# A change to a kernel

A Trainium2 kernel in Tile for eight cores. Each change is traced through the code before it is run; then its result is given, and at the end why.

## The inputs

From the reference program:

~~~python
kernel_name = 'mk_sandwich_d1_jaxref_r4_c83c6a'
~~~

The reference program's inputs, by name, type and shape, before any split over the cores:

~~~text
L0_attn_x: bfloat16 [1, 4096, 512]
L0_attn_A_log: bfloat16 [512, 16]
L0_attn_D_skip: bfloat16 [512]
L0_attn_W_x: bfloat16 [512, 96]
L0_attn_W_dt: bfloat16 [64, 512]
L0_attn_b_dt: bfloat16 [512]
L0_ffn_gate_w: bfloat16 [512, 8]
L0_ffn_w1: bfloat16 [8, 512, 2048]
L0_ffn_b1: bfloat16 [8, 2048]
L0_ffn_w2: bfloat16 [8, 2048, 512]
L0_ffn_b2: bfloat16 [8, 512]
L0_ffn_wd: bfloat16 [8, 512, 32]
L0_ffn_wu: bfloat16 [8, 32, 512]
L0_ffn_sw1: bfloat16 [512, 2048]
L0_ffn_sb1: bfloat16 [2048]
L0_ffn_sw2: bfloat16 [2048, 512]
L0_ffn_sb2: bfloat16 [512]
L0_ffn_swd: bfloat16 [512, 32]
L0_ffn_swu: bfloat16 [32, 512]
~~~

## The kernel

This version passes the check below. Parts that the changes do not touch are left out, as marked.

~~~python
import bisect
import concourse.bass as bass
import concourse.tile as tile
from concourse import mybir
from concourse.kernels.custom_comms.mesh import tile_mesh_einops_device
F32 = mybir.dt.float32
F16 = mybir.dt.float16
BF16 = mybir.dt.bfloat16
U32 = mybir.dt.uint32
ACT = mybir.ActivationFunctionType
ALU = mybir.AluOpType
RG = [list(range(8))]
CORES = ("core_a", "core_b", "hbm")
PM = 320
CAP = 640.0
RW = 536
CH = [(0, 1024, 320), (1024, 1024, 320), (2048, 1024, 320), (3072, 1024, 320)]
NC = len(CH)
NBC = 5
UNITS = []
for _c in range(NC):
    if UNITS and sum(CH[_z][1] for _z in UNITS[-1]) + CH[_c][1] <= 1024:
        UNITS[-1].append(_c)
    else:
        UNITS.append([_c])
def blocks(n):
    return [(o, min(128, n - o)) for o in range(0, n, 128)]
class V:
    def __init__(self, make, pool=None):
        self.make, self.pool, self._t = make, pool, None
        self.acc = {}
        self.left = 0
        self.end = 0.0
        self.held = False
    @property
    def t(self):
        if self._t is None:
            self._t = self.make()
        return self._t
    def __getitem__(self, k):
        return self.t[k]
class Op:
    __slots__ = ("eng", "dur", "fn", "pr", "deps", "succ", "nleft", "ready", "vs", "grp", "table", "xfer", "lat", "bulk", "n", "end", "name", "gen", "coll", "behind")
LAT = 0.16
GATE = 0.5
SOON = 0.5
GRP0 = ""
BLOCK = 1.2
LATEF = (2, 3)
SHP = (112, 122, 129, 142)
STEPS = (1, 2, 1, 1)
WBULK = 1.0
BBULK = 2.0
class Sched:
    def __init__(self, caps):
        self.ops, self.caps = [], dict(caps)
        self.pr = 0.0
        self.grp = None
        self.gen = 0
    def reset(self):
        self.ops = []
        self.gen += 1
        self.grp = None
    def op(self, eng, dur, fn, r=(), w=(), pr=None, grp=None, table=None, xfer=None, lat=LAT, bulk=None, name="", after=(), coll=False, behind=None):
        o = Op()
        o.eng, o.dur, o.fn, o.lat, o.bulk, o.table, o.xfer, o.name = eng, dur, fn, lat, bulk, table, xfer, name
        o.pr = self.pr if pr is None else pr
        o.grp = self.grp if grp is None else grp
        o.gen, o.coll, o.behind = self.gen, coll, behind
        o.deps, o.succ, o.vs, o.n = set(after), [], [], len(self.ops)
        for keys, write in ((r, False), (w, True)):
            for k in keys:
                v, s = k if isinstance(k, tuple) else (k, None)
                if v not in o.vs:
                    o.vs.append(v)
                for s2, (wr, rd) in v.acc.items():
                    if s is None or s2 is None or s == s2:
                        if wr is not None:
                            o.deps.add(wr)
                        if write:
                            o.deps.update(rd)
        for keys, write in ((r, False), (w, True)):
            for k in keys:
                v, s = k if isinstance(k, tuple) else (k, None)
                if write:
                    if s is None:
                        v.acc.clear()
                    v.acc[s] = (o, [])
                else:
                    v.acc.setdefault(s, (None, []))[1].append(o)
        o.deps.discard(o)
        o.deps = {d for d in o.deps if d.gen == self.gen}
        for v in o.vs:
            v.left += 1
        for d in o.deps:
            d.succ.append(o)
        o.nleft, o.ready, o.end = len(o.deps), 0.0, 0.0
        self.ops.append(o)
        return o
    def run(self):
# ... lines 101 to 103 left out
        last = {}
        for o in self.ops:
            if o.grp and o.eng in ("DVE", "POOL", "ACT"):
                last[(o.eng, o.grp)] = last.get((o.eng, o.grp), 0) + 1
            if o.nleft == 0:
                avail[o.eng].append(o)
        active = {e: None for e in engs}
        slots = {p: [0.0] * n for p, n in self.caps.items()}
# ... lines 112 to 115 left out
        def vready(o, r):
            need = {}
            for v in o.vs:
                if v.pool is not None and not v.held:
                    need[v.pool] = need.get(v.pool, 0) + 1
            for p, n in need.items():
                if len(slots[p]) < n:
                    return None
                r = max(r, slots[p][n - 1])
            return r
        while done < len(self.ops):
            best = None
            for e in engs:
                cand = []
                for o in avail[e]:
# ... lines 131 to 143 left out
                    if o.coll:
                        r = max(r, ring - 0.5, dma - GATE if o.pr >= 2.5 else 0.0)
                    cand.append((r, o))
                if not cand:
                    continue
                t0 = max(free[e], min(r for r, _ in cand))
                def cost(o):
                    return o.pr + (1000.0 if e == "ACT" and o.pr >= 10 and o.table is not None and o.table != table else 0.0)
# ... lines 152 to 165 left out
            avail[e].remove(o)
            order.append((t0, o))
            dur = o.dur
            if e == "PE":
# ... lines 170 to 176 left out
            end = t0 + dur
            if o.xfer is not None:
                s = max(dma + 0.3, t0 + 0.85) if o.coll else max(dma, end + 0.6)
                dma = s + o.xfer
                end = dma
            o.end = end
# ... lines 183 to 203 left out
            for x in o.succ:
                x.ready = max(x.ready, end + o.lat)
                x.nleft -= 1
                if x.nleft == 0:
                    avail[x.eng].append(x)
            done += 1
        return order
# ... lines 211 to 223 left out
def kernel(tc, ins, outs):
    nc = tc.nc
    out = outs[0]
    I = {k.replace("L0_attn_", "").replace("L0_ffn_", ""): v for k, v in ins.items()}
    I["gate_w"] = ins["L0_ffn_gate_w"]
    x = ins["L0_attn_x"]
    pid = nc.partition_id()
    from contextlib import ExitStack
    with ExitStack() as ctx:
        ctx.enter_context(nc.allow_low_precision("fp16/bf16 matmul operands"))
        ctx.enter_context(nc.allow_non_contiguous_dma("small parameter loads"))
        cst = ctx.enter_context(tc.tile_pool(name="cst", bufs=1))
# ... lines 236 to 238 left out
        dram = ctx.enter_context(tc.tile_pool(name="dram", bufs=1, space=bass.MemoryType.DRAM))
        ctx.enter_context(tc.manual_schedule())
        caps = dict(mm=5, ms=2, yp=1, bc=5, dA=4, dB=4, h=4, ys=1, yr=1, xq=2, x1=3, row=1, xtT=3, gm=2, gat=1, sm=1000,
                    shT=1, saT=2, sh=2, oh=1, xgr=1, xg=1, hT=1, aT=1, yT=1, ye=3, cr=2, sh2=1, og=1, of=1, six=2, gs=2)
        S = Sched(caps)
        op = S.op
        def st_(shape, dt_, name):
            v = V(None)
            v._t = cst.tile(shape, dt_, name=name)
            return v
        def vt(pool, shape, dt_, name, cap, bufs=None):
            def make():
                return pool.tile(shape, dt_, name=name, **({} if bufs is None else {"bufs": bufs}))
            return V(make, cap)
        def smt(name, w, dt_=F32):
            caps.setdefault("sm_" + name, 3)
            S.caps.setdefault("sm_" + name, 3)
            return vt(sm, [128, w], dt_, name, "sm_" + name, 3)
# ... lines 257 to 271 left out
        swu = st_([128, 512], BF16, "swu")
        aTs = st_([128, PM], BF16, "aT")
        saT = st_([128, 128], BF16, "saT")
        ident = st_([128, 128], F16, "ident")
        nhalf = st_([128, 4], F32, "nhalf")
        ebase = st_([128, 8], F32, "ebase")
        aneg = st_([128, 8], F32, "aneg")
        ones = st_([128, 128], F16, "ones")
        tri = st_([128, 128], F16, "tri")
        iota1 = st_([128, 128], F16, "iota1")
        iota8 = st_([128, 8], F32, "iota8")
        zero = st_([128, 256], BF16, "zero")
        one8 = st_([128, 8], F32, "one8")
        sel = st_([128, 128], F16, "sel")
        ddg = st_([128, 128], F16, "ddg")
        uu = st_([128, NC, 8, 128], F16, "uu")
        dt = st_([128, 4096], F16, "dt")
        dtx = st_([128, 4096], F16, "dtx")
        state = st_([128, 8], F32, "state")
        tids = {t: st_([128, 8], F16, f"tid{t}") for t in sorted({c[1] // 8 for c in CH})}
        cmb = []
        xds = []
        for q in range(NC):
            if q < NC - 1:
                v = V(None)
                v._t = dram.tile([CH[q][1], 512], BF16, name=f"cmb{q}")
                cmb.append(v)
            v = V(None)
            v._t = dram.tile([CH[q][1], RW], F16, name=f"xd{q}")
            xds.append(v)
        cmbh = []
        for hf in range(2):
            v = V(None)
            v._t = dram.tile([CH[NC - 1][1], 256], BF16, name=f"cmbh{hf}")
            cmbh.append(v)
        def dv(shape, dt_, name):
            v = V(None)
            v._t = dram.tile(shape, dt_, name=name)
            return v
        x1d = [dv([CH[q][1] // 8, 512], F16, f"x1d{q}") for q in range(NC)]
        shd = [dv([CH[q][1] // 8, 512], F16, f"shd{q}") for q in range(NC)]
        nmd = [dv([CH[q][1] // 8, 1], F32, f"nmd{q}") for q in range(NC)]
        ovf = st_([128, 1], F32, "ovf")
        flg = st_([1, 16], F32, "flg")
        flr = st_([1, 8, 16], F32, "flr")
        fli = st_([1, 1], mybir.dt.int32, "fli")
        xpds = [dv([32, n, 8, 128], F16, f"xpd{n}") for n in (1, NC - 1)]
        sm = ctx.enter_context(tc.tile_pool(name="sm", bufs=1))
        wk = ctx.enter_context(tc.tile_pool(name="wk", bufs=1))
        scn = ctx.enter_context(tc.tile_pool(name="scn", bufs=1))
        xs = vt(scn, [128, 4, 512], BF16, "bc", "bc", NBC)
        u = vt(wk, [128, 4, 8, 2, 64], F16, "hT", "hT", 1)
        uT = vt(wk, [128, 4, 8, 128], F16, "og", "og", 1)
        xpT = vt(wk, [128, 512], F16, "of", "of", 1)
        dlf = lambda: w2[0:64, 0:8, :].bitcast(F16).rearrange("p r f -> p (r f)")
        dlv = V(None)
        dlv._t = w2._t
        def dma(eng, out_, in_, kb, r=(), w=(), bulk=None, pr=None, name="", after=()):
            op("SP", 0.5, lambda: nc.sync.dma_start(out=out_(), in_=in_()), r=r, w=w, xfer=kb / 330.0, lat=1.9, bulk=bulk, pr=pr, name=name, after=after)
        S.pr = 0
        for k in range(4):
            dma("SP", lambda k=k: xs[:, k, :], lambda k=k: x[0, bass.ds(pid * 128 + 1024 * k, 128), :], 128, w=[(xs, k)])
        dma("SP", lambda: wx[:], lambda: I["W_x"][:, :].rearrange("(c p) e -> p c e", p=64), 150, w=[wx])
        for k in range(4):
            dma("SP", lambda k=k: sw1[:, k, :], lambda k=k: I["sw1"][128 * k:128 * k + 128, :], 512, w=[(sw1, k)])
        for h in range(2):
            dma("SP", lambda h=h: al[64 * h:64 * h + 64, :], lambda h=h: I["A_log"][:, 8 * h:8 * h + 8], 10, w=[(al, h)])
            dma("SP", lambda h=h: wdt[:, h, :], lambda: I["W_dt"][:, :], 15, w=[(wdt, h)])
            dma("SP", lambda h=h: bdt[64 * h:64 * h + 64, :], lambda: I["b_dt"][:].unsqueeze(1), 10, w=[(bdt, h)])
        S.pr = 1
        dma("SP", lambda: dsk[:], lambda: I["D_skip"][:].unsqueeze(1), 10, w=[dsk])
        dma("SP", lambda: gw[:], lambda: I["gate_w"][:, :].rearrange("(k p) e -> p k e", p=128), 60, w=[gw])
        S.pr = 0
        op("POOL", 0.05, lambda: nc.gpsimd.memset(ident[:], 0.0), w=[ident])
        op("POOL", 0.3, lambda: nc.gpsimd.affine_select(out=ident[:], in_=ident[:], compare_op=ALU.not_equal, fill=1.0, base=0,
                                                        pattern=[[-1, 128]], channel_multiplier=1), r=[ident], w=[ident])
        op("POOL", 0.05, lambda: nc.gpsimd.memset(nhalf[:], -0.5), w=[nhalf])
        op("ACT", 0.1, lambda: nc.scalar.activation(out=aneg[:], in_=al[:], func=ACT.Exp), r=[al], w=[aneg], table="exp")
        def ln_stats(in_ap, rin, t, eps, tag):
            st = smt("st" + tag, 6)
            mv = smt("mv" + tag, 2)
            ve = smt("ve" + tag, 1)
            rr = smt("rr" + tag, 1)
            op("DVE", 0.6, lambda: nc.vector.bn_stats(out=st[0:t, :], in_=in_ap()), r=rin, w=[st])
            op("DVE", 0.07, lambda: nc.vector.bn_aggr(out=mv[0:t, :], in_=st[0:t, :]), r=[st], w=[mv])
            op("DVE", 0.07, lambda: nc.vector.tensor_scalar(out=ve[0:t, :], in0=mv[0:t, 1:2], scalar1=eps, scalar2=None, op0=ALU.add), r=[mv], w=[ve])
            op("POOL", 0.5, lambda: nc.gpsimd.tensor_tensor(out=rr[0:t, :], in0=ve[0:t, :], in1=nhalf[0:t, 0:1], op=ALU.pow), r=[ve, nhalf], w=[rr])
            return mv, rr
        def coll(out_, in_, xfer, stream, r, w, after=(), **kw):
            op("POOL", 0.25, lambda: tile_mesh_einops_device(tc, out_(), in_(), replica_groups=RG, stream=stream, **kw),
               r=r, w=w, xfer=xfer, lat=0.9, name=stream, coll=True, after=after)
        for k in range(NC):
            S.pr = 0 if k == 0 else 0.5 + 0.1 * k
# ... lines 365 to 372 left out
                def tra(k=k, g=g, pt=pt):
                    for i in range(4):
                        nc.tensor.transpose(pt[:, i, :], u[:, k, 4 * g + i, :, :].rearrange("p h d -> p (h d)"), ident[:])
# ... lines 376 to 380 left out
                def wxm(k=k, g=g, xpp=xpp):
                    for c in range(4 * g, 4 * g + 4):
                        nc.tensor.matmul(xpp[:], lhsT=wx[:, c, :], rhs=uT[0:64, k, c, :], start=(c == 0), stop=(c == 7))
# ... lines 384 to 396 left out
            if k == 0:
                first_x = S.ops[-1]
        uuf = lambda: uu[:].rearrange("p c r f -> p (c r f)")
        dt_mm = []
        S.pr = 2
        op("POOL", 0.05, lambda: nc.gpsimd.memset(ones[:], 1.0), w=[ones])
        op("POOL", 0.25, lambda: nc.gpsimd.affine_select(out=tri[:], in_=ones[:], compare_op=ALU.is_gt, fill=0.0, base=0,
                                                         pattern=[[1, 128]], channel_multiplier=-1), r=[ones], w=[tri])
        op("POOL", 0.35, lambda: nc.gpsimd.iota(iota1[:], pattern=[[1, 128]], base=1, channel_multiplier=0, allow_small_or_imprecise_dtypes=True), w=[iota1])
        op("POOL", 0.08, lambda: nc.gpsimd.iota(iota8[:], pattern=[[1, 8]], base=0, channel_multiplier=0, allow_small_or_imprecise_dtypes=True), w=[iota8])
        for t, v in tids.items():
            op("POOL", 0.08, lambda t=t, v=v: nc.gpsimd.iota(v[:], pattern=[[t, 8]], base=1, channel_multiplier=1, allow_small_or_imprecise_dtypes=True), w=[v])
        op("POOL", 0.25, lambda: nc.gpsimd.memset(zero[:], 0.0), w=[zero])
        op("POOL", 0.05, lambda: nc.gpsimd.memset(one8[:], 1.0), w=[one8])
        op("POOL", 0.05, lambda: nc.gpsimd.memset(ovf[:], 0.0), w=[ovf])
        op("POOL", 0.05, lambda: nc.gpsimd.memset(ebase[:], 2.718281828459045), w=[ebase])
        for h in range(2):
            op("DVE", 0.1, lambda h=h: nc.vector.tensor_add(out=sel[:, 64 * h:64 * h + 64], in0=ident[:, 0:64], in1=ident[:, 64:128]), r=[ident], w=[(sel, h)])
        op("POOL", 0.1, lambda: nc.gpsimd.memset(ddg[:], 0.0), w=[ddg])
        for z in (wd, swd):
            op("POOL", 0.1, lambda z=z: nc.gpsimd.memset(z[:, 128:224], 0.0), w=[(z, 1)], pr=90)
        for z in (wu, swu):
            op("POOL", 0.3, lambda z=z: nc.gpsimd.memset(z[:], 0.0), w=[z], pr=90)
        for z in (aTs, saT):
            op("POOL", 0.2, lambda z=z: nc.gpsimd.memset(z[:], 0.0), w=[z], pr=90)
            op("POOL", 0.2, lambda z=z: nc.gpsimd.memset(z[32:33, :], 1.0), r=[z], w=[z], pr=90)
        op("DVE", 0.1, lambda: nc.vector.tensor_scalar(out=ddg[0:64, 0:64], in0=ident[0:64, 0:64], scalar1=dsk[:, 0:1], scalar2=None, op0=ALU.mult), r=[ident, dsk, ddg], w=[ddg])
        op("DVE", 0.1, lambda: nc.vector.tensor_scalar(out=aneg[:], in0=aneg[:], scalar1=-1.0, scalar2=None, op0=ALU.mult), r=[aneg], w=[aneg])
        def make_dt(cs, after=()):
            for c in cs:
                S.pr = 3 + c if c < 2 else 96 + c / 10
                zp = vt(psm, [128, 512], F32, "mm", "mm")
                s = slice(512 * c, 512 * c + 512)
                op("PE", 0.42, lambda s=s, zp=zp: nc.tensor.matmul(zp[:], lhsT=wdt[:].rearrange("p a b -> p (a b)"), rhs=dlf()[:, s], start=True, stop=True),
                   r=[wdt, (dlv, c // 2)], w=[zp], after=after)
                dt_mm.append(S.ops[-1])
                op("ACT", 0.57, lambda s=s, zp=zp: nc.scalar.activation(out=dt[:, s], in_=zp[:], func=ACT.Softplus, bias=bdt[:, 0:1]),
                   r=[zp, bdt], w=[(dt, c)], table="softplus")
                op("DVE", 0.34, lambda s=s: nc.vector.tensor_mul(out=dtx[:, s], in0=dt[:, s], in1=uuf()[:, s]), r=[(dt, c), (uu, c // 2)], w=[(dtx, c)])
        def zero_fill(q):
            if q == NC - 1:
                for hf in range(2):
                    for z in range(0, CH[q][1], 512):
                        dma("SP", lambda hf=hf, z=z: cmbh[hf][z:z + 512, :].rearrange("(p r) d -> p r d", p=128),
                            lambda: zero[:].unsqueeze(1).to_broadcast([128, 4, 256]), 256, r=[zero], w=[(cmbh[hf], z)], bulk=0.5)
                return
            for z in range(0, CH[q][1], 256):
                n = min(256, CH[q][1] - z)
                dma("SP", lambda q=q, z=z, n=n: cmb[q][z:z + n, :].rearrange("(p r) (h d) -> p (r h) d", p=128, h=2),
                    lambda n=n: zero[:].unsqueeze(1).to_broadcast([128, n // 64, 256]), n, r=[zero], w=[(cmb[q], z)], bulk=0.5)
        for q in range(NC):
            S.pr = 97.5 if q == 0 else 100 + 10 * q - 1
            zero_fill(q)
        def scan(c):
            o, T, _ = CH[c]
            tb = range(o // 512, (o + T - 1) // 512 + 1)
            yp = vt(psy, [128, 8, 64], F32, "yp", "yp", 1)
            toks = lambda ap, z: ap.rearrange("p (s a f) -> p s a f", s=8, a=2)[:, :, z, :]
            hs_ = []
            for j in range(8):
                S.pr = 100 + 10 * c - 12 + j
                bc = vt(scn, [128, 2, 1024], F16, "bc", "bc", NBC)
                for hh in range(2):
                    dma("SP", lambda hh=hh, bc=bc: bc[64 * hh:64 * hh + 64, :, 0:T],
                        lambda hh=hh, j=j: xpds[min(c, 1)][:, max(c - 1, 0), :, :].rearrange("(b n) r f -> b n (r f)", b=2)[:, 8 * hh + j, :].partition_broadcast(64),
                        T / 4, r=[xpds[min(c, 1)]], w=[(bc, hh)], bulk=BBULK, name="bc")
                dA = vt(scn, [128, 1024], F32, "dA", "dA", 4)
                op("ACT", T / 1e3 + 0.05, lambda j=j, dA=dA: nc.scalar.activation(out=dA[:, 0:T], in_=dt[:, o:o + T], func=ACT.Exp, scale=aneg[:, j:j + 1]),
                   r=[aneg] + [(dt, b) for b in tb], w=[dA], table="exp", name="dA")
                last_exp[(c, j)] = S.ops[-1]
                dB = vt(scn, [128, 1024], F16, "dB", "dB", 4)
                e, en, d = ("DVE", nc.vector, T / 1920 + 0.06) if c == 0 and j < 2 else ("POOL", nc.gpsimd, T / 512 * 1.04)
                h = vt(scn, [128, 1024], F16, "h", "h", 4)
                hs_.append(h)
                steps = [(T // STEPS[c] * z, T // STEPS[c] * (z + 1)) for z in range(STEPS[c])]
                for z0, z1 in steps:
                    op(e, d * (z1 - z0) / T + 0.02, lambda bc=bc, dB=dB, en=en, z0=z0, z1=z1: en.tensor_mul(
                        out=dB[:, z0:z1], in0=dtx[:, o + z0:o + z1], in1=bc[:, 0, z0:z1]),
                       r=[(bc, 0), (bc, 1)] + [(dtx, b) for b in range((o + z0) // 512, (o + z1 - 1) // 512 + 1)], w=[(dB, z0)], name="dB")
                for z0, z1 in steps:
                    def init(j=j, h=h, z0=z0):
                        return h[:, z0 - 1:z0] if z0 else 0.0 if c == 0 else state[:, j:j + 1]
                    op("DVE", (z1 - z0) / 468 + 0.05, lambda h=h, dA=dA, dB=dB, z0=z0, z1=z1, init=init: nc.vector.tensor_tensor_scan(
                        out=h[:, z0:z1], data0=dA[:, z0:z1], data1=dB[:, z0:z1], initial=init(), op0=ALU.mult, op1=ALU.add),
                       r=[dA, (dB, z0)] + ([(state, j)] if c and not z0 else []) + ([(h, z0 - T // STEPS[c])] if z0 else []), w=[(h, z0)], name="scan")
                if c < NC - 1:
                    op("ACT", 0.2, lambda j=j, h=h: nc.scalar.copy(out=state[:, j:j + 1], in_=h[:, T - 1:T]), r=[h], w=[(state, j)])
# ... lines 484 to 487 left out
                def selmm(j=j):
                    for q in (j - 1, j):
                        for z in range(2):
                            nc.tensor.matmul(yp[64 * z:64 * z + 64, :, :], lhsT=sel[:, 0:64], rhs=toks(hs_[q][:, 0:T], z), start=(q == 0), stop=False)
                op("PE", 0.75, selmm, r=[sel, hs_[j - 1], h], w=[yp], pr=20, name="sel")
            def dmm():
                for z in range(2):
                    nc.tensor.matmul(yp[64 * z:64 * z + 64, :, :], lhsT=ddg[:, 0:64], rhs=toks(uuf()[:, o:o + T], z), start=False, stop=True)
            op("PE", 0.48, dmm, r=[ddg, (uu, c)], w=[yp], pr=20)
            ys = vt(wk, [128, 512], F16, "ys", "ys", 1)
# ... lines 498 to 509 left out
        def owner(c, yr):
# ... lines 511 to 514 left out
            xq = vt(wk, [128, 512], BF16, "xq", "xq", 2)
            dma("SP", lambda: xq[0:t, :], lambda: x[0, bass.ds(pid * t + o, t), :], T / 8, w=[xq], pr=100 + 10 * c - 12)
            yt = vt(pss, [128, 512], F16, "ms", "ms")
            def tr():
                for r in range(8):
                    for z in range(2):
                        q = slice(64 * z, 64 * z + 64)
                        nc.tensor.transpose(yt[q, 64 * r:64 * r + 64], yr[q, r, :], ident[q, q])
# ... lines 523 to 540 left out
            def tr2():
                for k in range(4):
                    nc.tensor.transpose(tp[:, k, 0:t], row[0:t, 128 * k:128 * k + 128], ident[0:t, 0:t])
# ... lines 544 to 553 left out
            def gmm():
                for k in range(4):
                    nc.tensor.matmul(lg[0:t, :], lhsT=xtT[:, k, uo_:uo_ + t], rhs=gw[:, k, :], start=(k == 0), stop=(k == 3))
# ... lines 557 to 565 left out
            coll(lambda: gat[0:t, :, :], lambda: row[0:t, 520:536], 0.3, f"gat{c}", [(row, 2), (row, 3)], [gat], repeat="R p f -> S p R f")
            gat_op = S.ops[-1]
            ex, ex2, es = smt("ex", 8), smt("ex2", 8), smt("es", 1)
            if c == 0:
# ... lines 570 to 573 left out
            else:
                op("DVE", 0.07, lambda: nc.vector.tensor_scalar(out=ex[0:t, :], in0=lgs[0:t, :], scalar1=vmax[0:t, 0:1], scalar2=None, op0=ALU.subtract),
                   r=[lgs, vmax], w=[ex])
                op("POOL", 1.6, lambda: nc.gpsimd.tensor_tensor(out=ex2[0:t, :], in0=ebase[0:t, :], in1=ex[0:t, :], op=ALU.pow), r=[ex, ebase], w=[ex2], behind=gat_op if gat_op.gen == S.gen else None)
                op("DVE", 0.08, lambda: nc.vector.reduce_sum(out=es[0:t, :], in_=ex2[0:t, :], axis=mybir.AxisListType.X), r=[ex2], w=[es])
            op("DVE", 0.07, lambda: nc.vector.reciprocal(out=es[0:t, :], in_=es[0:t, :]), r=[es], w=[es])
            op("DVE", 0.07, lambda: nc.vector.tensor_scalar(out=row[0:t, 512:520], in0=ex2[0:t, :], scalar1=es[0:t, 0:1], scalar2=5.0,
# ... lines 581 to 583 left out
            if c - 2 in folds and c in LATEF:
                folds[c - 2].behind = S.ops[-1]
            op("DVE", 0.07, lambda: nc.vector.scalar_tensor_tensor(out=nm1[0:t, :], in0=mv[0:t, 0:1], scalar=-1.0, in1=r[0:t, 0:1],
                                                                   op0=ALU.mult, op1=ALU.mult), r=[mv, r], w=[nm1], pr=80)
# ... lines 588 to 590 left out
        def shared(u_):
# ... lines 592 to 600 left out
                    def mm(f4=f4, g=g, hp=hp):
                        f = 4 * g + f4
                        for k in range(4):
                            nc.tensor.matmul(hp[:, f4, 0:t], lhsT=sw1[:, k, 128 * f:128 * f + 128], rhs=xtT[:, k, 0:t], start=(k == 0), stop=(k == 3))
# ... lines 605 to 612 left out
            def am():
                for k in range(4):
                    nc.tensor.matmul(ap_[:, 0:t], lhsT=swd[:, 32 * k:32 * k + 128], rhs=xtT[:, k, 0:t], start=(k == 0), stop=(k == 3))
# ... lines 616 to 618 left out
            for g in range(8):
                def mm2(g=g):
                    for f in range(2 * g, 2 * g + 2):
                        nc.tensor.matmul(sp[0:t, :], lhsT=hT[:, f, 0:t], rhs=sw2[:, f, :], start=(f == 0), stop=False)
                op("PE", 0.53, mm2, r=[(sw2, g)] + [(hT, f) for f in range(2 * g, 2 * g + 2)], w=[sp], name="sL2")
            op("PE", 0.27, lambda: nc.tensor.matmul(sp[0:t, :], lhsT=aT[:, 0:t], rhs=swu[:], start=False, stop=True), r=[aT, swu], w=[sp])
            sh = vt(wk, [128, 512], F16, "sh", "sh", 2)
            op("ACT", 0.5, lambda: nc.scalar.copy(out=sh[0:t, :], in_=sp[0:t, :]), r=[sp], w=[sh], name="sh")
# ... lines 627 to 637 left out
        def dispatch(c, gat):
# ... lines 639 to 641 left out
            m = smt("m16", 16, F16)
            op("DVE", 0.07, lambda: nc.vector.tensor_copy(out=m[0:t, 0:8], in_=gat[0:t, :, bass.ds(pid, 1)].squeeze(2)), r=[gat], w=[(m, 0)])
            op("DVE", 0.07, lambda: nc.vector.tensor_copy(out=m[0:t, 8:16], in_=gat[0:t, :, bass.ds(pid + 8, 1)].squeeze(2)), r=[gat], w=[(m, 1)])
            pp = vt(pss, [128, 32], F32, "ms", "ms")
            def mm():
                nc.tensor.matmul(pp[0:t, 0:16], lhsT=tri[0:t, 0:t], rhs=m[0:t, :], start=True, stop=True)
                nc.tensor.matmul(pp[:, 16:32], lhsT=ones[0:t, :], rhs=m[0:t, :], start=True, stop=True)
# ... lines 649 to 651 left out
            for k in range(2):
                if prev is None:
                    op("POOL", 0.04, lambda k=k: nc.gpsimd.memset(inc[:, 9 * k:9 * k + 1], 0.0), w=[(inc, 2 + k)])
                else:
                    op("DVE", 0.07, lambda k=k: nc.vector.tensor_copy(out=inc[:, 9 * k:9 * k + 1], in_=prev[:, 9 * k + 8:9 * k + 9]), r=[prev], w=[(inc, 2 + k)])
# ... lines 657 to 684 left out
        def slots_of(c, key, mk8, rnd=0):
            o, T, P = CH[c]
            t = T // 8
            BLK = blocks(P)
            nb = len(BLK)
            if rnd:
                k0 = key
# ... lines 692 to 704 left out
            for b in range(1, nb):
                kn = smt(f"km{b}", 8)
                op("DVE", 0.08, lambda b=b, kn=kn, kp=km[-1]: nc.vector.scalar_tensor_tensor(out=kn[0:t, :], in0=eb[b][0:t, :], scalar=-128.0, in1=kp[0:t, :],
                                                                                             op0=ALU.mult, op1=ALU.add), r=[eb[b], km[-1]], w=[kn])
                km.append(kn)
            for b in range(1, nb):
                op("DVE", 0.08, lambda b=b: nc.vector.tensor_mul(out=tv(b), in0=eb[b][0:t, :], in1=tv(0)), r=[eb[b], (tid, 0)], w=[(tid, b)])
            for i in range(8):
                e, en, d = ("POOL", nc.gpsimd, 0.37) if i in (2, 5) else ("DVE", nc.vector, 0.13)
                op(e, d, lambda i=i, en=en: en.tensor_scalar(out=oh[0:t, i, :], in0=iota1[0:t, :], scalar1=km[-1][0:t, i:i + 1], scalar2=None,
                                                                op0=ALU.is_equal), r=[km[-1], iota1], w=[(oh, i)], name="oh")
            def vmm():
                for i in range(8):
                    nc.tensor.matmul(vp[:, 0:nb], lhsT=oh[0:t, i, :], rhs=tid[0:t, nb * i:nb * i + nb], start=(i == 0), stop=(i == 7))
            op("PE", 0.07 * 8, vmm, r=[oh, tid], w=[vp])
            vc, vs, gix, em, six = smt("vc", 3), smt("vs", 3), smt("gix", 3, U32), smt("em", 3), smt("six", 3, U32)
            op("DVE", 0.07, lambda: nc.vector.tensor_copy(out=vc[:, 0:nb], in_=vp[:, 0:nb]), r=[vp], w=[vc])
            op("DVE", 0.07, lambda: nc.vector.tensor_sub(out=vs[:, 0:nb - 1], in0=vc[:, 0:nb - 1], in1=vc[:, 1:nb]), r=[vc], w=[(vs, 0)])
# ... lines 723 to 725 left out
            for b, (bo, n) in enumerate(BLK):
                S.caps.setdefault(f"xgr{b}", 1)
                op("POOL", 0.96, lambda b=b, n=n: nc.gpsimd.indirect_dma_start(
                    out=xgr[b][:], out_offset=None, in_=xds[c][:, :],
                    in_offset=bass.IndirectOffsetOnAxis(ap=gix[:, b:b + 1], axis=0), bounds_check=T - 1, oob_is_err=False),
                   r=[gix, xds[c]], w=[xgr[b]], xfer=0.4, lat=1.2, name="gather")
            op("DVE", 0.07, lambda: nc.vector.tensor_scalar(out=em[:, 0:nb], in0=vs[:, 0:nb], scalar1=0.0, scalar2=8192.0, op0=ALU.is_equal, op1=ALU.mult), r=[vs], w=[em])
            op("DVE", 0.07, lambda: nc.vector.tensor_add(out=em[:, 0:nb], in0=em[:, 0:nb], in1=vs[:, 0:nb]), r=[em, vs], w=[em])
            op("DVE", 0.07, lambda: nc.vector.tensor_scalar(out=six[:, 0:nb], in0=em[:, 0:nb], scalar1=-1.0, scalar2=None, op0=ALU.add), r=[em], w=[six])
            S.grp = None
            return xgr, six
        def expert(c, xgr, six, last=True):
            o, T, P = CH[c]
            BLK = blocks(P)
# ... lines 740 to 744 left out
                def tr(b=b, tp=tp):
                    for k in range(4):
                        nc.tensor.transpose(tp[:, k, :], xgr[b][:, 128 * k:128 * k + 128], ident[:])
                op("PE", 0.28, tr, r=[ident, xgr[b]], w=[tp], name="xgT")
                if b % 2 == 0:
                    op("DVE", n / 390, lambda tp=tp, bo=bo, n=n: nc.vector.tensor_copy(out=xg[:, :, bo:bo + n], in_=tp[:, :, 0:n]), r=[tp], w=[(xg, b)])
                else:
                    op("ACT", 0.48, lambda tp=tp, bo=bo, n=n: nc.scalar.copy(out=xg[:, :, bo:bo + n], in_=tp[:, :, 0:n]), r=[tp], w=[(xg, b)])
            for b, (bo, n) in enumerate(BLK):
                op("DVE", 0.07, lambda b=b, n=n: nc.vector.tensor_copy(out=gs[0:n, b:b + 1], in_=xgr[b][0:n, bass.ds(pid + 512, 1)]), r=[xgr[b]], w=[(gs, b)])
            S.pr = 100 + 10 * c
            hT = vt(wk, [128, 16, PM], BF16, "hT", "hT", 1)
            ap_ = vt(psm, [128, PM], F32, "mm", "mm")
            aT = aTs
            def am():
                for k in range(4):
                    nc.tensor.matmul(ap_[:, 0:P], lhsT=wd[:, 32 * k:32 * k + 128], rhs=xg[:, k, 0:P], start=(k == 0), stop=(k == 3))
            S.grp = f"L1{c}"
            op("PE", P / 470, am, r=[xg, wd], w=[ap_])
            op("ACT", 0.1 + P / 1300, lambda: nc.scalar.activation(out=aT[0:32, 0:P], in_=ap_[0:32, 0:P], func=ACT.Gelu), r=[ap_], w=[(aT, 0)], table="gelu")
            for f in range(16):
                hp = vt(psm, [128, PM], F32, "mm", "mm")
                def mm(f=f, hp=hp):
                    for k in range(4):
                        nc.tensor.matmul(hp[:, 0:P], lhsT=w1[:, k, 128 * f:128 * f + 128], rhs=xg[:, k, 0:P], start=(k == 0), stop=(k == 3))
                op("PE", P / 480, mm, r=[xg, w1], w=[hp], name="L1")
                op("ACT", 0.16 + P / 1280, lambda f=f, hp=hp: nc.scalar.activation(out=hT[:, f, 0:P], in_=hp[:, 0:P], func=ACT.Gelu, bias=b1[:, f:f + 1]),
                   r=[hp, b1], w=[(hT, f)], table="gelu", name="gelu")
            S.grp = None
            t = T // 8
            cr = vt(wk, [128, 512], BF16, "cr", "cr", 2) if last else None
            if c == NC - 1:
                for hf in range(2):
                    S.pr = 100 + 10 * c
                    hs = slice(256 * hf, 256 * hf + 256)
                    for b, (bo, n) in enumerate(BLK):
                        yp = vt(psm, [128, 256], F32, "mm", "mm")
                        for g in range(4):
                            def mm3(g=g, bo=bo, n=n, yp=yp, hs=hs):
                                for f in range(4 * g, 4 * g + 4):
                                    nc.tensor.matmul(yp[0:n, :], lhsT=hT[:, f, bo:bo + n], rhs=w2[:, f, hs], start=(f == 0), stop=False)
                                if g == 3:
                                    nc.tensor.matmul(yp[0:n, :], lhsT=aT[:, bo:bo + n], rhs=wu[:, hs], start=False, stop=True)
                            op("PE", 0.53 + (0.13 if g == 3 else 0), mm3, r=[(w2, 2 * g), (w2, 2 * g + 1)] + [(hT, f) for f in range(4 * g, 4 * g + 4)]
                               + ([aT, wu] if g == 3 else []), w=[yp], name="L2")
                        ye = vt(wk, [128, 512], BF16, "ye", "ye", 3)
                        op("DVE", 0.35, lambda n=n, b=b, yp=yp, ye=ye: nc.vector.tensor_scalar(out=ye[0:n, 0:256], in0=yp[0:n, :], scalar1=gs[0:n, b:b + 1], scalar2=None,
                                                                                              op0=ALU.mult), r=[yp, (gs, b)], w=[ye], name="ye", pr=2)
                        op("POOL", 0.96, lambda n=n, b=b, ye=ye, hf=hf: nc.gpsimd.indirect_dma_start(
                            out=cmbh[hf][:, :], out_offset=bass.IndirectOffsetOnAxis(ap=six[0:n, b:b + 1], axis=0),
                            in_=ye[0:n, 0:256], in_offset=None, bounds_check=T - 1, oob_is_err=False), r=[ye, six], w=[cmbh[hf]], xfer=0.2, lat=1.6, name="scatter", pr=2)
                    S.pr = 2
                    if last:
                        coll(lambda hs=hs: cr[0:t, hs], lambda hf=hf: cmbh[hf][:], 2.92 * T / 1024, f"cmb{c}{hf}", [cmbh[hf]], [(cr, hf)],
                             reduce="R (S p) f -> S p f", op=ALU.add)
                return cr
            yT = vt(wk, [128, 4, PM], F16, "yT", "yT", 1)
            for d in range(4):
                yp = vt(psm, [128, PM], F32, "mm", "mm")
                for g in range(4):
                    def mm2(g=g, d=d, yp=yp):
                        for f in range(4 * g, 4 * g + 4):
                            nc.tensor.matmul(yp[:, 0:P], lhsT=w2[:, f, 128 * d:128 * d + 128], rhs=hT[:, f, 0:P], start=(f == 0), stop=False)
                        if g == 3:
                            nc.tensor.matmul(yp[:, 0:P], lhsT=wu[:, 128 * d:128 * d + 128], rhs=aT[:, 0:P], start=False, stop=True)
                    op("PE", P / 480 * (1 if g < 3 else 1.25), mm2,
                       r=[(w2, 2 * g), (w2, 2 * g + 1)] + [(hT, f) for f in range(4 * g, 4 * g + 4)] + ([aT, wu] if g == 3 else []), w=[yp], name="L2")
                op("ACT", 0.1 + P / 1280, lambda d=d, yp=yp: nc.scalar.copy(out=yT[:, d, 0:P], in_=yp[:, 0:P]), r=[yp], w=[(yT, d)], name="yT")
            S.pr = 60
            for b, (bo, n) in enumerate(BLK):
                tp = vt(psm, [128, 4, 128], F16, "mm", "mm")
                def tr2(bo=bo, n=n, tp=tp):
                    for d in range(4):
                        nc.tensor.transpose(tp[0:n, d, :], yT[:, d, bo:bo + n], ident[:])
                op("PE", 0.35, tr2, r=[yT, ident], w=[tp])
                ye = vt(wk, [128, 512], BF16, "ye", "ye", 3)
                op("ACT", 0.6, lambda n=n, b=b, tp=tp, ye=ye: nc.scalar.activation(out=ye[0:n, :], in_=tp[0:n, :, :].rearrange("p d f -> p (d f)"), func=ACT.Copy,
                                                                             scale=gs[0:n, b:b + 1]), r=[tp, (gs, b)], w=[ye], name="ye")
                op("POOL", 0.96, lambda n=n, b=b, ye=ye: nc.gpsimd.indirect_dma_start(
                    out=cmb[c][:, :], out_offset=bass.IndirectOffsetOnAxis(ap=six[0:n, b:b + 1], axis=0),
                    in_=ye[0:n, :], in_offset=None, bounds_check=T - 1, oob_is_err=False), r=[ye, six], w=[cmb[c]], xfer=0.4, lat=1.6, name="scatter")
            if not last:
                return None
            coll(lambda: cr[0:t, :], lambda: cmb[c][:], 5.83 * T / 1024, f"cmb{c}", [cmb[c]], [cr], reduce="R (S p) f -> S p f", op=ALU.add)
            folds[c] = S.ops[-1]
            return cr
        def final(c, x1, sh, cr):
            o, T, _ = CH[c]
            t = T // 8
            S.pr = 50 if c < NC - 1 else 3
            x1, nm1 = x1
            cst_ = smt("cstf", 1)
            late = c == NC - 1
            e, en, d = ("DVE", nc.vector, 0.66) if late else ("POOL", nc.gpsimd, 1.1)
            op(e, d, lambda: en.tensor_add(out=sh[0:t, :], in0=sh[0:t, :], in1=cr[0:t, :]), r=[sh, cr], w=[sh], name="facc")
            mv, r = ln_stats(lambda: sh[0:t, :], [sh], t, 1e-5 * 25.0, "f")
            op("DVE", 0.07, lambda: nc.vector.scalar_tensor_tensor(out=cst_[0:t, :], in0=mv[0:t, 0:1], scalar=-1.0, in1=r[0:t, 0:1],
                                                                   op0=ALU.mult, op1=ALU.mult), r=[mv, r], w=[cst_])
            op("DVE", 0.07, lambda: nc.vector.tensor_add(out=cst_[0:t, :], in0=cst_[0:t, :], in1=nm1[0:t, :]), r=[cst_, nm1], w=[cst_])
            if late:
                op("DVE", 0.46, lambda: nc.vector.tensor_scalar(out=sh[0:t, :], in0=sh[0:t, :], scalar1=r[0:t, 0:1], scalar2=cst_[0:t, 0:1],
                                                                op0=ALU.mult, op1=ALU.add), r=[sh, cst_, r], w=[sh])
            else:
                op("ACT", 0.5, lambda: nc.scalar.activation(out=sh[0:t, :], in_=sh[0:t, :], func=ACT.Identity, scale=r[0:t, 0:1], bias=cst_[0:t, 0:1]),
                   r=[sh, cst_, r], w=[sh], name="fln")
            of = vt(wk, [128, 512], BF16, "of", "of", 1)
            og = vt(wk, [128, 8, 512], BF16, "og", "og", 1)
            nh = 2 if late else 1
            for hf in range(nh):
                hs = slice(512 // nh * hf, 512 // nh * (hf + 1))
                op(e, d / nh, lambda hs=hs: en.tensor_add(out=of[0:t, hs], in0=sh[0:t, hs], in1=x1[0:t, hs]), r=[sh, x1], w=[(of, hf)], name="fadd")
                coll(lambda hs=hs: og[0:t, :, hs], lambda hs=hs: of[0:t, hs], 2.9 * T / 1024 / nh, f"out{c}{hf}", [(of, hf)], [(og, hf)], repeat="R p f -> S p R f")
                dma("SP", lambda hs=hs: out[0, o:o + T, hs].rearrange("(r p) f -> p r f", r=8), lambda hs=hs: og[0:t, :, hs], T / nh, r=[(og, hf)], pr=60, name="out")
        last_exp = {}
        shs, x1s, crs = {}, {}, {}
        make_dt(range(2))
        yrs = {0: scan(0)}
        first_bc = last_exp[(0, 0)]
        make_dt(range(2, 8), after=[last_exp[(0, 7)]])
        yrs[1] = scan(1)
        S.pr = 96
        for k in range(4):
            dma("SP", lambda k=k: w1[:, k, :], lambda k=k: I["w1"][0][128 * k:128 * k + 128, :], 512, w=[(w1, k)], bulk=WBULK, after=[first_bc if k > 1 else first_x])
        S.pr = 96.5
        for dst, src in ((sb1, I["sb1"][:]), (b1, I["b1"][0])):
# ... lines 870 to 876 left out
        for dst, src in ((sw2, I["sw2"][:, :]), (w2, I["w2"][0])):
            for g in range(8):
                dma("SP", lambda dst=dst, g=g: dst[:, 2 * g:2 * g + 2, :],
                    lambda src=src, g=g: src[256 * g:256 * g + 256, :].rearrange("(k p) f -> p k f", p=128), 256, w=[(dst, g)], bulk=WBULK,
                    after=dt_mm if dst is w2 else ())
        for c in range(NC):
            yr = yrs[c] if c in yrs else scan(c)
            x1, xtT, gat = owner(c, yr)
            xgr, six = slots_of(c, *dispatch(c, gat))
            u_ = unit_of[c][0]
            if c == UNITS[u_][-1]:
                shs.update(shared(u_))
            x1s[c], crs[c] = x1, expert(c, xgr, six)
            if c == UNITS[u_][-1]:
                for c_ in UNITS[u_]:
                    final(c_, x1s[c_], shs[c_], crs[c_])
        S.pr = 90
        op("DVE", 0.1, lambda: nc.vector.tensor_copy(out=flg[:], in_=ovf[0:1, 0:1].to_broadcast([1, 16])), r=[ovf], w=[flg])
        coll(lambda: flr[:], lambda: flg[:], 0.1, "flag", [flg], [flr], repeat="R p f -> S p R f", after=[z for z in S.ops if z.name == "scatter"][-3:-2])
        op("DVE", 0.1, lambda: nc.vector.reduce_max(out=flg[:, 0:1], in_=flr[:, :, 0], axis=mybir.AxisListType.X), r=[flr], w=[flg])
        op("DVE", 0.1, lambda: nc.vector.tensor_copy(out=fli[:], in_=flg[:, 0:1]), r=[flg], w=[fli])
        order = S.run()
# ... lines 899 to 901 left out
        with tc.If(over > 0):
# ... lines 903 to 905 left out
            for c in range(NC):
# ... lines 907 to 915 left out
                for rnd in range(rounds):
                    xgr, six = slots_of(c, key, mk8, rnd)
                    cr = expert(c, xgr, six, last=rnd == rounds - 1)
                x1 = vt(wk, [128, 512], F16, "x1", "x1", 3)
                nm1 = smt("nm1", 1)
# ... lines 921 to 924 left out
                final(c, (x1, nm1), sh, cr)
            for o in S.ops:
                o.fn()
~~~

## The check

Each version is built for the chip and then run in the instruction-level simulator with its race detector on. The run must end, and the outputs must be finite and agree with the reference within bounds. A version can fail by a data race, a semaphore race, a deadlock, NaN or inf, wrong values, a read of memory that it has not written, or a refusal by the build. The simulator fills memory that was never written with NaN and refuses most reads of bytes that still belong to an earlier tile. Tile gives a tile its slot at its first write; tiles of one tag take their slots in the order in which the code first writes them, while other ready work may be reordered; a deadlock over slots is found when the kernel is built.

## Change 1, to the kernel above

~~~diff
--- before.py
+++ after.py
@@ -48,7 +48,7 @@
 BLOCK = 1.2
 LATEF = (2, 3)
 SHP = (112, 122, 129, 142)
-STEPS = (1, 2, 1, 1)
+STEPS = (1,3,1,1)
 WBULK = 1.0
 BBULK = 2.0
 class Sched:
~~~

### Trace

1. The diff has one hunk, the constant `STEPS = (1, 2, 1, 1)` becoming `(1,3,1,1)`. It is read in `scan(c)` only, among the printed lines, and alters chunk c=1: the column ranges of the `dB` and `h` tiles (both `[128, 1024]` F16 in pool `scn`, four slots per tag), the dependency keys `(dB, z0)` and `(h, z0)`, and the op counts on DVE and POOL. No shape, pool, semaphore or PSUM bank is edited.

2. Ranges by hand. `steps = [(T // STEPS[c] * z, T // STEPS[c] * (z + 1)) for z in range(STEPS[c])]`. For c=0, `CH[0]` gives T=1024, one step: (0, 1024). For c=1 under the old value, 512·z: (0, 512), (512, 1024). Under the new value 1024 // 3 = 341, so (0, 341), (341, 682), (682, 1023). For c=2 and c=3: (0, 1024). The last range of c=1 ends at 1023, because 3·341 = 1023. Column 1023 lies in no step.

3. Are the odd starts legal operands? `dB[:, 341:682]` in F16 starts 682 bytes into the tile, `dA[:, 341:682]` in F32 starts 1364 bytes in. The Trainium skill's SBUF page asks only for a start at a multiple of the element size, 2 for fp16 and 4 for fp32. Both hold, and the same goes for 682 (1364 and 2728 bytes). The `dtx` slices start at 1024, 1365 and 1706, also even bytes. Legal on GpSimd and VectorE alike.

4. Do the chained scan steps keep their order? At z0=341, `init` returns `h[:, z0 - 1:z0]`, column 340, written by step (0, 341). The key read is `(h, z0 - T // STEPS[c])` = (h, 0), which is the key that step wrote. At z0=682 the column is 681 and the key (h, 341). Keys match, and Tile tracks the tile accesses itself. The `dtx` blocks: (1024+341)//512 = 2 to (1024+681)//512 = 3, then 1706//512 = 3 to 2046//512 = 3; each covers its slice. The chain is in order.

5. Who writes column 1023 of `h` in chunk 1? The only printed writer of `h` is the scan, `out=h[:, z0:z1]`, with the three ranges of step 2. `dB` likewise is written only as `out=dB[:, z0:z1]`, but it is read only over the same ranges, so its missing column is never read in the printed code. For `h` the readers go further:
`nc.scalar.copy(out=state[:, j:j + 1], in_=h[:, T - 1:T])` reads column 1023, and runs since c=1 < NC-1 = 3.
`rhs=toks(hs_[q][:, 0:T], z)` in `selmm` reads columns 0 to 1023; the rearrange with s=8, a=2, f=64 puts column 1023 in z=1.
Neither range was changed with the steps. The lines around `selmm` are partly left out, but a writer of `h` there would have to serve a column that the passing version already covers in its second step, and the printed copy to `state` takes it as the scan's result.

6. What does that column hold? Chunk 0 makes eight `h` tiles over four slots, all written 0 to 1023. Chunk 1's first `h` tile therefore takes a slot that an earlier tile filled, and its column 1023 still belongs to that tile. The state copy for j=0 of chunk 1 has key `r=[h]`, so the kernel's own `Sched` orders it after all three scan steps; it reads those two bytes per partition. The simulator refuses most reads of bytes that belong to an earlier tile. If the bytes had instead been fresh, they would be NaN; chunk 0's full-width writes rule that out.

7. Remaining places. The op count on POOL grows by one `dB` step per j, and DVE by one scan step per j. The slot counts for `dA`, `dB`, `h` and `bc` are unchanged, each tile still has its first write at z0=0, and the order from `S.run()` follows the same tile keys. The left-out part of `run` cannot be followed, but no printed line makes a new slot cycle. No new data race is likely: Tile tracks the tile accesses itself.

8. Weighing. The uncovered column arises on every schedule, since the integer division fixes the ranges before anything is ordered. It is met at the first chunk-1 state copy or `sel` matmul, well before any output value could be compared. Wrong values or NaN would come only if the read were let through. The forecast is a refused read of stale tile bytes at `h[:, 1023]`.

Verdict before the run: it reads memory that it has not written, or goes out of bounds (chance of passing: 3 in 100).

### Result

The version read memory that it had not written, or went out of bounds.

~~~text
concourse.bass_interp.WorkerFailure: Worker process crashed during simulation: 1 (exit code 1), 3 (exit code 1), 5 (exit code 1), 7 (exit code 1)
Worker 1 raised RuntimeError: Attempt to read data for sbuf tensor h_591 (id: 110) accessed memory that's potentially conflicting with
- h_500 (line 251, id: 94)
(The other workers' errors are in this exception's `raised`, and on stderr.)
~~~

## Why change 1 failed

Another version passed the same check. Against the failing version (the hunks that bear on the fault; 6 others are left out):

~~~diff
--- before.py
+++ after.py
@@ -48,7 +48,7 @@
 BLOCK = 1.2
 LATEF = (2, 3)
 SHP = (112, 122, 129, 142)
-STEPS = (1,3,1,1)
+STEPS = (1, 2, 1, 1)
 WBULK = 1.0
 BBULK = 2.0
 class Sched:
~~~

The message says that a read of `h_591` touched memory that may still belong to `h_500`. In `scan`, `steps` uses `T // STEPS[c]`. For chunk 1, T is 1024, and 1024 // 3 = 341, so the three ranges are (0, 341), (341, 682) and (682, 1023). The scan writes `out=h[:, z0:z1]`, so it never writes column 1023 of any chunk-1 `h` tile.

Two printed readers still span it: `in_=h[:, T - 1:T]`, copied to `state`, and `rhs=toks(hs_[q][:, 0:T], z)` in `selmm`. Chunk 0 makes eight full-width `h` tiles over four slots, so a chunk-1 tile reuses a slot, and its last column holds an older tile's data. `h_591` is likely a chunk-1 tile and `h_500` the tile formerly in its slot. The message names neither the reading instruction nor the chunk.

The deciding rule is the check's stated refusal to read bytes of an earlier tile, and the message confirms it. The first hunk restores 2, which gives 512 and 1024, so every column is written. That cures the fault rather than silencing the check.

A chip would be harmed too (not run): by the code, `state` would seed chunk 2 with a stale value, and the last token of chunk 1 would be summed into `yp` from stale data.

The trace in hindsight. The forecast was right. Steps 2 and 5 decided it: 3·341 = 1023 leaves column 1023 unwritten by the scan, and both `h[:, T-1:T]` and `hs_[q][:, 0:T]` read it. Step 6 explained why the refusal names an earlier tile. Recounted, the ranges, the byte starts (682 and 1364; 1364 and 2728), the `dtx` blocks and the keys `(h, 0)` and `(h, 341)` agree with the code. Step 5's remark on a possible writer in left-out lines was inference, and the result settles only this much: none filled the column before the read that was refused. Step 7 set the unseen part of `run` aside. Whether the state copy or the `sel` matmul read first stays open.

To carry over. When a constant that splits a tile by integer division changes, multiply the piece length back by the count. If the product falls short of the width, check whether any reader still takes the full width or the last column.
